# A change to a kernel

A Trainium2 kernel in raw Bass. Each change is traced through the code before it is run; then its result is given, and at the end why.

## The inputs

From the reference program:

~~~python
kernel_name = 'mk_conv_seq_d4_conv_nhwc256_r4_2fbc25'
~~~

The reference program's inputs, by name, type and shape:

~~~text
x: float32 [8, 16, 16, 64]
L0_conv_wq: float32 [64, 8]
L0_conv_bq: float32 [8]
L0_conv_wk: float32 [64, 8]
L0_conv_bk: float32 [8]
L0_conv_wv: float32 [64, 64]
L0_conv_bv: float32 [64]
L1_conv_gn_scale: float32 [64]
L1_conv_gn_bias: float32 [64]
L1_conv_Wq: float32 [64, 64]
L1_conv_bq: float32 [64]
L1_conv_Wk: float32 [64, 64]
L1_conv_bk: float32 [64]
L1_conv_Wv: float32 [64, 64]
L1_conv_bv: float32 [64]
L1_conv_Wo: float32 [64, 64]
L1_conv_bo: float32 [64]
L2_conv_in_proj_w: float32 [192, 64]
L2_conv_in_proj_b: float32 [192]
L2_conv_out_w: float32 [64, 64]
L2_conv_out_b: float32 [64]
L2_conv_w1: float32 [256, 64]
L2_conv_b1: float32 [256]
L2_conv_w2: float32 [64, 256]
L2_conv_b2: float32 [64]
L2_conv_g1: float32 [64]
L2_conv_beta1: float32 [64]
L2_conv_g2: float32 [64]
L2_conv_beta2: float32 [64]
L3_conv_w1: float32 [1, 1, 64, 128]
L3_conv_b1: float32 [128]
L3_conv_g1: float32 [128]
L3_conv_be1: float32 [128]
L3_conv_m1: float32 [128]
L3_conv_v1: float32 [128]
L3_conv_w2: float32 [3, 3, 4, 128]
L3_conv_b2: float32 [128]
L3_conv_g2: float32 [128]
L3_conv_be2: float32 [128]
L3_conv_m2: float32 [128]
L3_conv_v2: float32 [128]
L3_conv_w3: float32 [1, 1, 128, 64]
L3_conv_b3: float32 [64]
~~~

## The kernel

This version passes the check below. Parts that the changes do not touch are left out, as marked.

~~~python
from contextlib import ExitStack
import concourse.bass as bass
from concourse import mybir
F32 = mybir.dt.float32
F32R = mybir.dt.float32r
ALU = mybir.AluOpType
ACT = mybir.ActivationFunctionType
AX = mybir.AxisListType
IMAGES, SIDE, CH = 8, 16, 64
TOK = SIDE * SIDE
PAIRS = IMAGES // 2
GROUPS = PAIRS // 2
BLK = TOK // 128
RC = CH // 8
HEADS, HD = 8, 8
# ... lines 16 to 18 left out
PAD = SIDE + 2
HEX_RUNS = [[(-1, 0), (0, 0), (1, 0)], [(0, -1), (0, 1)], [(1, -1), (-1, 1)]]
NB = sum(len(run) for run in HEX_RUNS)
EPS_GN, EPS_LN, EPS_BN = 1e-6, 1e-5, 1e-3
# ... lines 23 to 30 left out
COL["in_proj_b"] = len(COL)
COL["L2_conv_b1"] = len(COL) + 2
COLS = COL["L2_conv_b1"] + FH
STRIPS, CONV_BLOCKS = 4, CM // 32
# ... lines 35 to 41 stand in the diff
def pack_width(pack):
    return sum(n for _, n in PACKS[pack])
def build(nc, t, out):
    ctx = ExitStack()
    with ctx:
        def sb(name, *shape):
            return ctx.enter_context(nc.sbuf_tensor(name, list(shape), F32))
        def sem(name):
            return ctx.enter_context(nc.semaphore(name))
        low = [ctx.enter_context(nc.psum_tensor(f"bank{i}", [128, 512], F32)) for i in range(6)]
        duo = ctx.enter_context(nc.psum_tensor("duo", [128, 1024], F32))
        bank = [b[:, :] for b in low] + [duo[:, 0:512], duo[:, 512:1024]]
        S_BANK = bank[0:3]
        T_BANK = bank[3:5]
        O_BANK = bank[5]
        W_BANK = bank[6:8]
        CAST_BANKS = [(bank[0], bank[1]), (bank[2], bank[3])]
        D_BANK = bank[4:6]
        head_cast = sb("head_cast", 128, 2 * PAIRS, 128)
# ... lines 61 to 66 stand in the diff
        for p, parts in PACKS.items():
            at = 0
            for name, n in parts:
                table[name] = packed[p][:, at:at + n]
                at += n
        vcol, ident, centre = table["vcol"], table["ident"], table["centre"]
        inT = table["inT_bd"].rearrange("p (k m) -> p k m", k=3)
# ... lines 74 to 77 left out
        wvo1 = sb("wvo1", 128, 128)
# ... lines 79 to 81 left out
        qb8 = sb("qb8", 128, 1)
# ... lines 83 to 92 left out
        probT = sb("probT", 128, 4, BLK, TOK)
        nmax = sb("nmax", 128, 2 * IMAGES, BLK)
        rsum = sb("rsum", 128, 2 * IMAGES, BLK)
        rrec = sb("rrec", 128, 2 * IMAGES, BLK)
# ... lines 97 to 109 stand in the diff
        v1 = sb("v1", 128, PAIRS * BLK, 128)
        zT = sb("zT", 128, PAIRS, TOK)
        q2 = sb("q2", 128, PAIRS, TOK)
# ... lines 113 to 123 stand in the diff
        lnv = sb("lnv", 128, 2, 512)
        rstd = sb("rstd", 128, 2, 512)
        xhat = sb("xhat", 128, 2, 512)
        x1 = sb("x1", 128, GROUPS, 512)
# ... lines 128 to 131 left out
        x3 = sq
        fin = sb("fin", 128, GROUPS, 512)
        x_in = [sem(f"x_in{j}") for j in range(PAIRS)]
        tables_in = {p: sem(f"{p}_in") for p in PACKS}
# ... lines 136 to 141 stand in the diff
        prep_ps = sem("prep_ps")
        prep_sb = sem("prep_sb")
        qk0_ps, q0_sb = sem("qk0_ps"), sem("q0_sb")
        kz0_act, kz0_dve = sem("kz0_act"), sem("kz0_dve")
        v0_ps, v0_sb = sem("v0_ps"), sem("v0_sb")
        scores_ps = sem("scores_ps")
        max_ready = sem("max_ready")
        exp_done = sem("exp_done")
        norm_done = sem("norm_done")
        probT_ps, probT_sb = sem("probT_ps"), sem("probT_sb")
        pv_ps = sem("pv_ps")
        attn_out = sem("attn_out")
        stats_sb, gstats_ps, gstats_sb = sem("stats_sb"), sem("gstats_ps"), sem("gstats_sb")
        gvar_ready, grs_ready = sem("gvar_ready"), sem("grs_ready")
        h_ready = sem("h_ready")
        qkv1_ps, q1_sb, k1_sb, v1_sb = sem("qkv1_ps"), sem("q1_sb"), sem("k1_sb"), sem("v1_sb")
        kv2_border = sem("kv2_border")
# ... lines 159 to 165 stand in the diff
        lnv_sb, rstd_sb = sem("lnv_sb"), sem("rstd_sb")
        xhat_sb, ln_out = sem("xhat_sb"), sem("ln_out")
        ff_ps, ff_act, ff_dve = sem("ff_ps"), sem("ff_act"), sem("ff_dve")
        c1_ps, c1_sb, c2_ps, c2_sb = sem("c1_ps"), sem("c1_sb"), sem("c2_ps"), sem("c2_sb")
        shift_dve, shift_pool = sem("shift_dve"), sem("shift_pool")
        bn_ready = sem("bn_ready")
        c3_ps, fin_sb = sem("c3_ps"), sem("fin_sb")
        def col(name, k=0):
            r = COL[name] + k
            return vcol[:, r:r + 1]
        def hexview(buf, j, run, rows=SIDE, row0=0):
            (q0, r0), (q1_, r1_) = run[0], run[1]
            step = (r1_ - r0) * PAD + (q1_ - q0)
            base = buf[:, j, 1 + r0 + row0:1 + r0 + row0 + rows, 1 + q0:1 + q0 + SIDE]
            a = [list(x) for x in base.ap]
            return bass.AP(tensor=base.tensor, offset=base.offset,
                           ap=[a[0], [step, len(run)]] + a[1:])
        def rep(ap, n):
            a = [list(x) for x in ap.ap]
# ... lines 185 to 192 stand in the diff
            d, f = (slice(1, SIDE), slice(0, SIDE - 1)) if s == 0 else (slice(0, SIDE - 1), slice(1, SIDE))
            return engine.tensor_copy(strips[32 * s:32 * s + 32, c % 2, r, :, 1:1 + SIDE, d],
                                      strips[32:64, c % 2, r, :, 1:1 + SIDE, f])
        @block.sync
        def _(sp):
# ... lines 198 to 206 left out
            sp.wait_ge(stored, 16 * GROUPS)
        @block.gpsimd
        def _(pool):
            g = nc.gpsimd
            g.memset(flat(kz0[:, :, :]), 0.0).then_inc(zeroed, 1)
            g.memset(flat(kz1[:, :, :]), 0.0).then_inc(zeroed, 1)
            g.memset(strips[:, :, :, :, :, :].rearrange("p a b c d e -> p (a b c d e)"), 0.0)\
                .then_inc(zeroed, 1)
            g.memset(flat(head_cast[:, :, :]), 0.0).then_inc(pool_step, 1)
# ... lines 216 to 222 stand in the diff
                .then_inc(consts, 1)
            pool.wait_ge(tables_in["p0"], 16)
            for buf, k in ((k2, 1), (v2, 2)):
                for h in range(GROUPS):
                    g.tensor_scalar(buf[:, 2 * h:2 * h + 2, :, :].rearrange("p a b c -> p (a b c)"),
# ... lines 228 to 247 stand in the diff
                                avprod[:, j % 2, 1:NB - 1:2, :], ALU.add).then_inc(avsum_sb, 1)
            for c in range(4):
                pool.wait_ge(c1_sb, CONV_BLOCKS * (c + 1))
                shift(g, c, 3, 0)
                shift(g, c, 3, 2).then_inc(shift_pool, 1)
        @block.scalar
        def _(act):
# ... lines 255 to 258 left out
            s.activation(qb8[:, :], col("L1_conv_bq"), ACT.Copy, scale=CH ** -0.5).then_inc(qb8_ready, 1)
            act.wait_ge(zeroed, 1)
            for gr in range(GROUPS):
                act.wait_ge(qk0_ps, gr + 1)
                qb, kb, _ = L0_BANKS[gr]
                s.activation(q0[:, gr, :], qb[:, 0:TOK], ACT.Relu, bias=col("L0_conv_bq")).then_inc(q0_sb, 1)
                for n in range(2):
                    h = slice(32 * n, 32 * n + 32)
                    s.activation(kz0[h, 4 * gr + n, :], kb[h, 0:TOK], ACT.Relu,
                                 bias=col("L0_conv_bk")[h]).then_inc(kz0_act, 1)
            def exps(n):
                act.wait_ge(max_ready, n + 1)
                if n >= 3:
                    act.wait_ge(norm_done, BLK * (n - 2))
                for b in range(BLK):
                    s.activation(prob[:, n % 3, b, :], S_BANK[n % 3][:, b * TOK:(b + 1) * TOK], ACT.Exp,
                                 bias=nmax[:, n, b:b + 1], accum_out=rsum[:, n, b:b + 1]).then_inc(exp_done, 1)
            def copy_probT(n):
                act.wait_ge(probT_ps, n + 1)
# ... lines 278 to 318 stand in the diff
                else:
                    act.wait_ge(d_ps, n - 1)
                    act.wait_ge(var_ps, n - 1)
                s.activation(sq[:, n % 2, :], D_BANK[n % 2], ACT.Square, bias=cb[:, n // 2:n // 2 + 1])\
                    .then_inc(sq_sb, 1)
            def inverse_std(n):
                act.wait_ge(var_ps, n + 1)
                s.activation(lnv[:, n % 2, :], bank[6], ACT.Ln, bias=epsln[:, :]).then_inc(lnv_sb, 1)
# ... lines 327 to 329 left out
                s.activation(rstd[:, n % 2, :], lnv[:, n % 2, :], ACT.Exp, scale=-0.5).then_inc(rstd_sb, 1)
            def relu_ff(gr):
                for h in range(FH):
                    m = 4 * gr + 2 * h
                    act.wait_ge(ff_ps, m + 1)
                    s.activation(ffh[:, gr, h, 0, :], bank[m % 4], ACT.Relu,
                                 bias=col("L2_conv_b1", h)).then_inc(ff_act, 1)
            def conv1_out(c):
# ... lines 338 to 343 left out
                for r in range(CONV_BLOCKS):
                    h = slice(32 * r, 32 * r + 32)
                    s.activation(strips[32:64, c % 2, r, :, 1:1 + SIDE, :],
                                 bank[c][h, :].rearrange("p (j a b) -> p j a b", j=2, b=SIDE),
                                 ACT.Relu, bias=bnsh[h, 0:1], scale=bninv[h, 0:1]).then_inc(c1_sb, 1)
# ... lines 349 to 371 left out
        def _(dve):
            v = nc.vector
            step = [0]
            def done(ins):
                step[0] += 1
                ins.then_inc(dve_step, 1)
                dve.wait_ge(dve_step, step[0])
            dve.wait_ge(tables_in["p0"], 16)
            dve.wait_ge(zeroed, 1)
            for gr in range(GROUPS):
                dve.wait_ge(qk0_ps, gr + 1)
                for n in range(2, 4):
                    h = slice(32 * n, 32 * n + 32)
                    v.tensor_scalar(kz0[h, 4 * gr + n, :], L0_BANKS[gr][1][h, 0:TOK],
                                    col("L0_conv_bk")[h], 0.0, ALU.add, ALU.max).then_inc(kz0_dve, 1)
                dve.wait_ge(v0_ps, gr + 1)
                v.tensor_copy(flat(v0[:, 4 * gr:4 * gr + 4, :]), L0_BANKS[gr][2]).then_inc(v0_sb, 1)
            def maxes(n):
                dve.wait_ge(scores_ps, n + 1)
                v.tensor_reduce(nmax[:, n, :], S_BANK[n % 3].rearrange("p (b m) -> p b m", b=BLK),
                                AX.X, ALU.max, negate=True).then_inc(max_ready, 1)
            def normalise(n):
                dve.wait_ge(exp_done, BLK * (n + 1))
# ... lines 395 to 397 left out
                for b in range(BLK):
                    v.tensor_scalar(probn[:, n % 2, b, :], prob[:, n % 3, b, :], rrec[:, n, b:b + 1], None,
                                    ALU.mult).then_inc(norm_done, 1)
            def residual(p):
                j = p % PAIRS
                dve.wait_ge(pv_ps, p + 1)
# ... lines 404 to 445 stand in the diff
                v.tensor_copy(wvo1[:, :], W_BANK[0][:, 0:128])
                v.tensor_copy(outc[:, :], W_BANK[0][:, 128:256])
                v.tensor_copy(flat(w2c[:, :, :]), W_BANK[0][:, 256:384])
                v.tensor_copy(cb[:, 0:2], W_BANK[0][:, 384:386])
                v.tensor_tensor(cb[:, 2:3], W_BANK[0][:, 386:387], col("L1_conv_bo"), ALU.add)\
                    .then_inc(prep_sb, 1)
            def batch_norm_variances():
                for k, nm in enumerate(("L3_conv_v1", "L3_conv_v2")):
                    ins = v.tensor_scalar(bnv[:, k:k + 1], col(nm), EPS_BN, None, ALU.add)
                ins.then_inc(bn_ready, 1)
            def batch_norm():
                dve.wait_ge(bn_ready, 2)
                for k, (gm, b, mn, be) in enumerate((("L3_conv_g1", "L3_conv_b1", "L3_conv_m1", "L3_conv_be1"),
                                                     ("L3_conv_g2", "L3_conv_b2", "L3_conv_m2", "L3_conv_be2"))):
                    v.tensor_tensor(bnv[:, k:k + 1], col(b), col(mn), ALU.subtract)
                    done(v.tensor_tensor(bninv[:, k:k + 1], bnr[:, k:k + 1], col(gm), ALU.mult))
                    ins = v.scalar_tensor_tensor(out=bnsh[:, k:k + 1], in0=bnv[:, k:k + 1],
# ... lines 463 to 538 stand in the diff
                dst, gain, shift = ((x1, "L2_conv_g1", "L2_conv_beta1") if n < 2
                                    else (x2, "L2_conv_g2", "L2_conv_beta2"))
                dve.wait_ge(rstd_sb, n + 1)
                v.scalar_tensor_tensor(out=xhat[:, gr, :], in0=D_BANK[gr], scalar=cb[:, n // 2:n // 2 + 1],
                                       in1=rstd[:, gr, :], op0=ALU.add, op1=ALU.mult).then_inc(xhat_sb, 1)
# ... lines 544 to 546 left out
            def relu_ff(gr):
                for h in range(FH):
                    m = 4 * gr + 2 * h + 1
                    dve.wait_ge(ff_ps, m + 1)
                    v.tensor_scalar(ffh[:, gr, h, 1, :], bank[m % 4], col("L2_conv_b1", h), 0.0,
                                    ALU.add, ALU.max).then_inc(ff_dve, 1)
# ... lines 553 to 577 left out
        def _(pe):
            mm = nc.tensor.matmul
            pe.wait_ge(tables_in["p0"], 16)
            for gr in range(GROUPS):
                v_bank = L0_BANKS[gr][2]
                for j in range(2):
                    pe.wait_ge(x_in[2 * gr + j], 16)
                    for n in range(2):
                        ins = mm(L0_BANKS[gr][n][64 * j:64 * j + 64, 0:TOK],
                                 table["wqk0"][:, 64 * n:64 * n + 64], xT[:, 2 * gr + j, :],
                                 start=True, stop=True)
                ins.then_inc(qk0_ps, 1)
                for j in range(2):
                    for b in range(BLK):
                        ins = mm(v_bank[:, (2 * j + b) * 128:(2 * j + b + 1) * 128],
                                 xT[:, 2 * gr + j, b * 128:b * 128 + 128], table["wv0_bd"],
                                 start=True, stop=True)
                ins.then_inc(v0_ps, 1)
            def scores(n):
                if n >= 3:
                    pe.wait_ge(exp_done, BLK * (n - 2))
                if n < IMAGES:
                    pe.wait_ge(q0_sb, n // 4 + 1)
                    pe.wait_ge(kz0_act, 2 * (n // 4 + 1))
                    pe.wait_ge(kz0_dve, 2 * (n // 4 + 1))
                    if n == 2:
                        pe.wait_ge(v0_sb, 2)
# ... lines 605 to 612 stand in the diff
                             start=True, stop=True)
                ins.then_inc(scores_ps, 1)
            def transposes(n):
                pe.wait_ge(norm_done, BLK * (n + 1))
# ... lines 617 to 622 left out
                for mb in range(BLK):
                    for b in range(BLK):
                        ins = nc.tensor.transpose(T_BANK[n % 2][:, mb * TOK + b * 128:mb * TOK + b * 128 + 128],
                                                  probn[:, n % 2, b, mb * 128:mb * 128 + 128], ident)
                ins.then_inc(probT_ps, 1)
            def attend(p):
                j = p % PAIRS
                pe.wait_ge(probT_sb, 2 * p + 2)
                if p:
                    pe.wait_ge(attn_out, p)
# ... lines 633 to 639 stand in the diff
                        ins = mm(O_BANK[64 * i:64 * i + 64, 0:TOK], val[:, 2 * j + mb, 64 * i:64 * i + 64],
                                 probT[:, (2 * p + i) % 4, mb, :], start=mb == 0, stop=mb == BLK - 1)
                ins.then_inc(pv_ps, 1)
            def prepare():
# ... lines 644 to 649 left out
                for h in range(FH):
                    mm(b[:, 256 + h * CH:256 + h * CH + CH], table["w2"][:, h * 128:h * 128 + 128],
                       centre[:, 0:CH], start=True, stop=True)
# ... lines 653 to 686 stand in the diff
                    for h in range(2):
                        for jp in range(2):
                            row = 64 * h + 32 * jp
                            ins = mm(duo[row:row + 32, k0 * 128:k1 * 128], head_sum[:, 16 - 16 * gr:48 - 16 * gr],
                                     qkprod[:, jp, k0:k1, 128 * h:128 * h + 128],
# ... lines 692 to 750 stand in the diff
                    ins = mm(o, outc[:, :], avsum[:, j % 2, k, :], start=False, stop=k == NB // 2 - 1)
                ins.then_inc(av_used, 1)
            def variance(n):
                pe.wait_ge(sq_sb, n + 1)
                if n:
                    pe.wait_ge(lnv_sb, n)
                mm(bank[6], table["mean64"], sq[:, n % 2, :], start=True, stop=True).then_inc(var_ps, 1)
            def feed_forward1(gr):
                pe.wait_ge(ln_out, gr + 1)
                for h in range(FH):
                    for i in range(2):
# ... lines 762 to 764 left out
                        mm(bank[m % 4], w1T[:, i, h, :], x1[:, gr, :], start=True, stop=True).then_inc(ff_ps, 1)
            def feed_forward2(gr):
                mm(D_BANK[gr], centre, x1[:, gr, :], start=True, stop=False)
                for h in range(FH):
                    pe.wait_ge(ff_act, 2 * gr + h + 1)
                    pe.wait_ge(ff_dve, 2 * gr + h + 1)
                    for i in range(2):
                        ins = mm(D_BANK[gr][64 * i:64 * i + 64, :], w2c[:, h, :], ffh[:, gr, h, i, :],
                                 start=False, stop=h == FH - 1)
                ins.then_inc(d_ps, 1)
            def conv1(c):
# ... lines 776 to 780 left out
                mm(bank[c], c1[:, i, :], x2[:, gr, :], start=True, stop=True).then_inc(c1_ps, 1)
            def conv2(c):
# ... lines 783 to 788 left out
                for ty in range(3):
                    for r in range(CONV_BLOCKS):
                        ins = mm(bank[7 - c % 2][32 * r:32 * r + 32, :], ctap[:, r, ty, :],
                                 strips[:, c % 2, r, :, ty:ty + SIDE, :], start=ty == 0, stop=ty == 2)
                ins.then_inc(c2_ps, 1)
            def conv3(gr):
                for i in range(2):
                    pe.wait_ge(c2_sb, 2 * gr + i + 1)
# ... lines 797 to 811 stand in the diff
            feed_forward1(1)
            variance(2)
            feed_forward2(1)
# ... lines 815 to 826 left out
def packed_inputs(inputs):
    import numpy as np
    f = {k: np.asarray(v) for k, v in inputs.items()}
    part = {name: np.zeros((128, n), np.float32) for p in PACKS.values() for name, n in p}
# ... lines 831 to 863 left out
    for r in range(CONV_BLOCKS):
        for ty in range(3):
            for tx in range(3):
                for g in range(8):
                    at = 32 * (3 * r + ty) + 4 * g
                    m = 32 * r + 4 * g
                    part["ctap"][32 * tx + 4 * g:32 * tx + 4 * g + 4, at:at + 4] = \
                        f["L3_conv_w2"][ty, tx, :, m:m + 4]
# ... lines 872 to 877 stand in the diff
    arrays = {p: np.concatenate([part[name] for name, _ in parts], axis=1) for p, parts in PACKS.items()}
    x = f["x"].reshape(PAIRS, 2, TOK, CH)
    arrays["xT"] = np.ascontiguousarray(x.transpose(1, 3, 0, 2).reshape(128, PAIRS * TOK))
# ... lines 881 to 894 left out
~~~

## The check

Each version is built for the chip and then run in the instruction-level simulator with its race detector on. The run must end, and the outputs must be finite and agree with the reference within bounds. A version can fail by a data race, a semaphore race, a deadlock, NaN or inf, wrong values, a read of memory that it has not written, or a refusal by the build. The simulator fills memory that was never written with NaN and refuses most reads of bytes that still belong to an earlier tile.

## Change 1, to the kernel above

~~~diff
--- before.py
+++ after.py
@@ -35,7 +35,7 @@
 PACKS = {
     "p0": [("wqk0", 128), ("wv0_bd", 128), ("vcol", COLS), ("ident", 128)],
     "p1": [("wq1_bd", 128), ("wk1_bd", 128), ("wv1T_bd", 128), ("wo1_bd", 128), ("pairavg", 128),
-           ("centre", 128)],
+           ("centre", 128), ("pairdiff", 128)],
     "p2": [("inT_bd", 3 * 128), ("outw_bd", 128), ("w1T", 2 * FH * 128), ("w2", DFF),
            ("mean64", 128), ("head_sum", 48), ("c1", 2 * CM), ("ctap", CONV_BLOCKS * 3 * 32), ("c3", CH)],
 }
@@ -61,6 +61,7 @@
         head_cast_r = ctx.enter_context(nc.sbuf_tensor("head_cast_r", [128, 2 * PAIRS, 128], F32R))
         epsln = sb("epsln", 128, 1)
         minus_half = sb("minus_half", 128, 4)
+        epsgn = sb("epsgn", 128, 3)
         zeros = sb("zeros", 128, 2 * PAD * PAD)
         packed = {p: sb(p, 128, pack_width(p)) for p in PACKS}
         table = {}
@@ -97,13 +98,11 @@
         yT = sb("yT", 128, PAIRS, TOK)
         bnst = sb("bnst", 128, PAIRS, 6)
         mv = sb("mv", 128, PAIRS, 2)
-        sq4 = sb("sq4", 128, PAIRS)
-        gmv = sb("gmv", 128, PAIRS, 2)
+        gmv = sb("gmv", 128, PAIRS, 3)
         gvar = sb("gvar", 128, PAIRS)
         grs = sb("grs", 128, PAIRS)
         gsc = sb("gsc", 128, PAIRS)
         gbi = sb("gbi", 128, PAIRS)
-        gtmp = sb("gtmp", 128, PAIRS)
         hT = sb("hT", 128, PAIRS, TOK)
         q1 = sb("q1", 128, PAIRS, TOK)
         kz1 = sb("kz1", 128, IMAGES, TOK)
@@ -113,11 +112,11 @@
         k2 = sb("k2", 128, PAIRS, PAD, PAD)
         v2 = sb("v2", 128, PAIRS, PAD, PAD)
         qkprod = sb("qkprod", 128, 2, NB, TOK)
-        smax = sb("smax", 128, 128)
-        sexp = sb("sexp", 128, NB, 128)
-        att = sb("att", 128, NB, 128)
-        att_hi = ctx.enter_context(nc.sbuf_tensor("att_hi", [128, NB, 128], F32R))
-        att_lo = ctx.enter_context(nc.sbuf_tensor("att_lo", [128, NB, 128], F32R))
+        smax = sb("smax", 128, 2, 64)
+        sexp = sb("sexp", 128, 2, NB, 64)
+        att = sb("att", 128, 2, NB, 64)
+        att_hi = ctx.enter_context(nc.sbuf_tensor("att_hi", [128, 2, NB, 64], F32R))
+        att_lo = ctx.enter_context(nc.sbuf_tensor("att_lo", [128, 2, NB, 64], F32R))
         avsum = sb("avsum", 128, 2, NB // 2, TOK)
         avprod = qkprod
         sq = sb("sq", 128, 2, 512)
@@ -136,6 +135,7 @@
         stored = sem("stored")
         zeroed = sem("zeroed")
         consts = sem("consts")
+        eps_ready = sem("eps_ready")
         pool_step = sem("pool_step")
         dve_step = sem("dve_step")
         qb8_ready = sem("qb8_ready")
@@ -159,7 +159,8 @@
         qkv2_ps, q2_sb, k2_sb, v2_sb = sem("qkv2_ps"), sem("q2_sb"), sem("k2_sb"), sem("v2_sb")
         prod_dve, prod_pool = sem("prod_dve"), sem("prod_pool")
         hexs_ps, cast_r = sem("hexs_ps"), sem("cast_r")
-        hex_shift, hex_exp, att_ready = sem("hex_shift"), sem("hex_exp"), sem("att_ready")
+        hex_shift, hex_exp = sem("hex_shift"), sem("hex_exp")
+        att_f32, att_upper, att_lower = sem("att_f32"), sem("att_upper"), sem("att_lower")
         cast_ps, avprod_sb, avsum_sb = sem("cast_ps"), sem("avprod_sb"), sem("avsum_sb")
         av_used = sem("av_used")
         d_ps, sq_sb, var_ps = sem("d_ps"), sem("sq_sb"), sem("var_ps")
@@ -185,8 +186,11 @@
             return bass.AP(tensor=ap.tensor, offset=ap.offset, ap=[a[0], [0, n]] + a[1:])
         block = ctx.enter_context(nc.Block())
         NATT = 2 * IMAGES
-        SLOTS = NATT + 4
+        SLOTS = NATT + 7
         L0_BANKS = [(bank[6], bank[7], bank[5]), (bank[3], bank[4], bank[2])]
+        PROJ2 = [(bank[6], bank[7], bank[6])] * 2 + [(bank[1], bank[2], bank[0])] * 2
+        UNITS = [(0, 0), (1, 0), (0, 1), (1, 1), (2, 0), (3, 0), (2, 1), (3, 1)]
+        LAST_UNIT = [3, 4, 7, 8]
         def flat(ap):
             return ap.rearrange("p a b -> p (a b)")
         def shift(engine, c, r, s):
@@ -216,7 +220,9 @@
             g.memset(minus_half[:, :], -0.5).then_inc(pool_step, 1)
             g.memset(epsln[:, :], EPS_LN).then_inc(pool_step, 1)
             g.memset(zeros[:, :], 0.0).then_inc(pool_step, 1)
-            pool.wait_ge(pool_step, 4)
+            g.memset(epsgn[:, :], 0.0).then_inc(pool_step, 1)
+            pool.wait_ge(pool_step, 5)
+            g.memset(epsgn[:, 1:2], EPS_GN).then_inc(eps_ready, 1)
             v = head_cast[:, :, :].rearrange("p u (a b) -> p u a b", b=HD)
             g.affine_select(out=v, in_=v, compare_op=ALU.not_equal, fill=1.0, base=0,
                             pattern=[[-16, 2 * PAIRS], [-1, 16], [0, HD]], channel_multiplier=1)\
@@ -228,20 +234,20 @@
                                     zeros[:, :], col("in_proj_b", k), None, ALU.add).then_inc(kv2_border, 1)
             pool.wait_ge(bn_ready, 1)
             g.tensor_tensor(bnr[:, :], bnv[:, :], minus_half[:, 0:2], ALU.pow).then_inc(bn_ready, 1)
-            for gr in range(GROUPS):
-                pool.wait_ge(gvar_ready, gr + 1)
-                g.tensor_tensor(grs[:, 2 * gr:2 * gr + 2], gvar[:, 2 * gr:2 * gr + 2],
-                                minus_half[:, 0:2], ALU.pow).then_inc(grs_ready, 1)
             for j in range(PAIRS):
-                pool.wait_ge(q2_sb, j // 2 + 1)
-                pool.wait_ge(k2_sb, j // 2 + 1)
+                pool.wait_ge(gvar_ready, j + 1)
+                g.tensor_tensor(grs[:, j:j + 1], gvar[:, j:j + 1], minus_half[:, 0:1], ALU.pow)\
+                    .then_inc(grs_ready, 1)
+            for j in range(PAIRS):
+                pool.wait_ge(q2_sb, j + 1)
+                pool.wait_ge(k2_sb, j + 1)
                 if j == 2:
                     pool.wait_ge(hexs_ps, 1)
                 q = rep(q2[:, j, :].rearrange("p (a b) -> p a b", b=SIDE), 2)
                 g.tensor_tensor(qkprod[:, j % 2, 5:7, :].rearrange("p k (a b) -> p k a b", b=SIDE),
                                 q, hexview(k2, j, HEX_RUNS[2]), ALU.mult).then_inc(prod_pool, 1)
             for j in range(PAIRS):
-                pool.wait_ge(avprod_sb, 2 * j + 2)
+                pool.wait_ge(avprod_sb, LAST_UNIT[j])
                 if j >= 2:
                     pool.wait_ge(av_used, j - 1)
                 g.tensor_tensor(avsum[:, j % 2, :, :], avprod[:, j % 2, 0:NB - 1:2, :],
@@ -278,41 +284,45 @@
                 if n >= 4:
                     act.wait_ge(pv_ps, n // 2 - 1)
                 s.activation(flat(probT[:, n % 4, :, :]), T_BANK[n % 2], ACT.Copy).then_inc(probT_sb, 1)
-            def keys_queries1(gr):
-                if gr == 0:
+            def keys_queries1(j):
+                if j == 0:
                     act.wait_ge(qb8_ready, 1)
                     act.wait_ge(zeroed, 2)
-                act.wait_ge(qkv1_ps, 3 * gr + 1)
-                s.activation(flat(q1[:, 2 * gr:2 * gr + 2, :]), W_BANK[0],
-                             ACT.Identity, bias=qb8[:, :], scale=CH ** -0.5).then_inc(q1_sb, 1)
-                act.wait_ge(qkv1_ps, 3 * gr + 2)
+                act.wait_ge(qkv1_ps, 3 * j + 1)
+                s.activation(q1[:, j, :], W_BANK[0][:, 0:TOK], ACT.Identity, bias=qb8[:, :],
+                             scale=CH ** -0.5).then_inc(q1_sb, 1)
+                act.wait_ge(qkv1_ps, 3 * j + 2)
                 for i in range(2):
                     h = slice(64 * i, 64 * i + 64)
-                    s.activation(kz1[h, 4 * gr + i:4 * gr + i + 3:2, :],
-                                 W_BANK[1][h, :].rearrange("p (a b) -> p a b", a=2), ACT.Identity,
+                    s.activation(kz1[h, 2 * j + i, :], W_BANK[1][h, 0:TOK], ACT.Identity,
                                  bias=col("L1_conv_bk")[h]).then_inc(k1_sb, 1)
-            def keys_queries2(gr, banks):
+            def keys_queries2(j):
                 act.wait_ge(kv2_border, 4)
-                act.wait_ge(qkv2_ps, 3 * gr + 1)
-                s.activation(flat(q2[:, 2 * gr:2 * gr + 2, :]), banks[0],
-                             ACT.Identity, bias=col("in_proj_b", 0)).then_inc(q2_sb, 1)
-                act.wait_ge(qkv2_ps, 3 * gr + 2)
-                s.activation(k2[:, 2 * gr:2 * gr + 2, 1:1 + SIDE, 1:1 + SIDE],
-                             banks[1].rearrange("p (j a b) -> p j a b", j=2, b=SIDE),
+                act.wait_ge(qkv2_ps, 3 * j + 1)
+                s.activation(q2[:, j, :], PROJ2[j][0][:, 0:TOK], ACT.Identity, bias=col("in_proj_b", 0))\
+                    .then_inc(q2_sb, 1)
+                act.wait_ge(qkv2_ps, 3 * j + 2)
+                s.activation(k2[:, j, 1:1 + SIDE, 1:1 + SIDE],
+                             PROJ2[j][1][:, 0:TOK].rearrange("p (a b) -> p a b", b=SIDE),
                              ACT.Identity, bias=col("in_proj_b", 1)).then_inc(k2_sb, 1)
             for n in range(SLOTS):
                 if n < NATT:
                     exps(n)
                 if 2 <= n < NATT + 2:
                     copy_probT(n - 2)
-                if n in (7, 11):
-                    keys_queries1(n // 4 - 1)
-                if n == 15:
-                    keys_queries2(0, W_BANK)
-            keys_queries2(1, S_BANK)
-            act.wait_ge(hex_shift, 1)
-            s.activation(flat(sexp[:, :, :]), flat(sexp[:, :, :]), ACT.Exp, scale=float(HD) ** -0.5)\
-                .then_inc(hex_exp, 1)
+                if n in (6, 8, 10, 12):
+                    keys_queries1(n // 2 - 3)
+                if n in (13, 15, 17, 19):
+                    if n == 13:
+                        s.preload_act_table_set("natural_log_exp_and_others")
+                    keys_queries2((n - 13) // 2)
+            for c in range(2):
+                act.wait_ge(hex_shift, c + 1)
+                s.activation(flat(sexp[:, c, :, :]), flat(sexp[:, c, :, :]), ACT.Exp,
+                             scale=float(HD) ** -0.5).then_inc(hex_exp, 1)
+            for c in range(2):
+                act.wait_ge(att_f32, c + 1)
+                s.activation(flat(att_hi[:, c, :, :]), flat(att[:, c, :, :]), ACT.Copy).then_inc(att_upper, 1)
             def squares(n):
                 if n < 2:
                     act.wait_ge(av_used, 2 * n + 2)
@@ -404,42 +414,32 @@
                 bias, src, dst = (col("L0_conv_bv"), xT, yT) if p < PAIRS else (cb[:, 2:3], yT, zT)
                 v.scalar_tensor_tensor(out=dst[:, j, :], in0=O_BANK[:, 0:TOK], scalar=bias, in1=src[:, j, :],
                                        op0=ALU.add, op1=ALU.add).then_inc(attn_out, 1)
-            def stats(gr):
-                dve.wait_ge(attn_out, 2 * gr + 2)
-                pr = slice(2 * gr, 2 * gr + 2)
-                for f, o, i in ((v.bn_stats, bnst, yT), (v.bn_aggr, mv, bnst)):
-                    for j in (2 * gr, 2 * gr + 1):
-                        f(o[:, j, :], i[:, j, :]).then_inc(dve_step, 1)
-                    step[0] += 2
-                    dve.wait_ge(dve_step, step[0])
-                done(v.tensor_tensor(sq4[:, pr], mv[:, pr, 0], mv[:, pr, 0], ALU.mult))
-                v.tensor_tensor(mv[:, pr, 1], mv[:, pr, 1], sq4[:, pr], ALU.add).then_inc(stats_sb, 1)
-            def group_variance(gr):
-                pr = slice(2 * gr, 2 * gr + 2)
-                dve.wait_ge(gstats_ps, gr + 1)
-                v.tensor_copy(flat(gmv[:, pr, :]), W_BANK[0][:, 0:4]).then_inc(gstats_sb, 1)
-                dve.wait_ge(gstats_sb, gr + 1)
-                done(v.tensor_tensor(gtmp[:, pr], gmv[:, pr, 0], gmv[:, pr, 0], ALU.mult))
-                v.scalar_tensor_tensor(out=gvar[:, pr], in0=gmv[:, pr, 1], scalar=EPS_GN, in1=gtmp[:, pr],
-                                       op0=ALU.add, op1=ALU.subtract).then_inc(gvar_ready, 1)
-            def group_norm(gr):
-                pr = slice(2 * gr, 2 * gr + 2)
-                dve.wait_ge(grs_ready, gr + 1)
-                done(v.tensor_scalar(gsc[:, pr], grs[:, pr], col("L1_conv_gn_scale"), None, ALU.mult))
-                done(v.tensor_tensor(gtmp[:, pr], gmv[:, pr, 0], gsc[:, pr], ALU.mult))
-                done(v.tensor_scalar(gbi[:, pr], gtmp[:, pr], -1.0, col("L1_conv_gn_bias"),
-                                     ALU.mult, ALU.add))
-                for j in (2 * gr, 2 * gr + 1):
-                    v.tensor_scalar(hT[:, j, :], yT[:, j, :], gsc[:, j:j + 1], gbi[:, j:j + 1],
-                                    ALU.mult, ALU.add).then_inc(h_ready, 1)
-            def values1(gr):
-                dve.wait_ge(qkv1_ps, 3 * gr + 3)
-                v.tensor_copy(flat(v1[:, 4 * gr:4 * gr + 4, :]), W_BANK[0]).then_inc(v1_sb, 1)
-            def values2(gr, b):
+            def stats(j):
+                dve.wait_ge(attn_out, j + 1)
+                done(v.bn_stats(bnst[:, j, :], yT[:, j, :]))
+                v.bn_aggr(mv[:, j, :], bnst[:, j, :]).then_inc(stats_sb, 1)
+            def group_variance(j):
+                dve.wait_ge(gstats_ps, j + 1)
+                dve.wait_ge(eps_ready, 1)
+                v.tensor_tensor(gmv[:, j, :], W_BANK[0][:, 0:3], epsgn[:, :], ALU.add).then_inc(gstats_sb, 1)
+                dve.wait_ge(gstats_sb, j + 1)
+                v.scalar_tensor_tensor(out=gvar[:, j:j + 1], in0=gmv[:, j, 2:3], scalar=gmv[:, j, 2:3],
+                                       in1=gmv[:, j, 1:2], op0=ALU.mult, op1=ALU.add).then_inc(gvar_ready, 1)
+            def group_norm(j):
+                dve.wait_ge(grs_ready, j + 1)
+                done(v.tensor_scalar(gsc[:, j:j + 1], grs[:, j:j + 1], col("L1_conv_gn_scale"), None, ALU.mult))
+                done(v.scalar_tensor_tensor(out=gbi[:, j:j + 1], in0=gmv[:, j, 0:1], scalar=gsc[:, j:j + 1],
+                                            in1=col("L1_conv_gn_bias"), op0=ALU.mult, op1=ALU.subtract))
+                v.tensor_scalar(hT[:, j, :], yT[:, j, :], gsc[:, j:j + 1], gbi[:, j:j + 1],
+                                ALU.mult, ALU.subtract).then_inc(h_ready, 1)
+            def values1(j):
+                dve.wait_ge(qkv1_ps, 3 * j + 3)
+                v.tensor_copy(flat(v1[:, 2 * j:2 * j + 2, :]), W_BANK[0][:, 0:TOK]).then_inc(v1_sb, 1)
+            def values2(j):
                 dve.wait_ge(kv2_border, 4)
-                dve.wait_ge(qkv2_ps, 3 * gr + 3)
-                v.tensor_scalar(v2[:, 2 * gr:2 * gr + 2, 1:1 + SIDE, 1:1 + SIDE],
-                                b.rearrange("p (j a b) -> p j a b", j=2, b=SIDE),
+                dve.wait_ge(qkv2_ps, 3 * j + 3)
+                v.tensor_scalar(v2[:, j, 1:1 + SIDE, 1:1 + SIDE],
+                                PROJ2[j][2][:, 0:TOK].rearrange("p (a b) -> p a b", b=SIDE),
                                 col("in_proj_b", 2), None, ALU.add).then_inc(v2_sb, 1)
             def prepared():
                 dve.wait_ge(prep_ps, 1)
@@ -463,76 +463,78 @@
                                                  scalar=bninv[:, k:k + 1], in1=col(be),
                                                  op0=ALU.mult, op1=ALU.add)
                 ins.then_inc(bn_ready, 1)
-            def key_products(gr):
-                for j in (2 * gr, 2 * gr + 1):
-                    dve.wait_ge(q2_sb, gr + 1)
-                    dve.wait_ge(k2_sb, gr + 1)
-                    if gr:
-                        dve.wait_ge(hexs_ps, gr)
-                    k0 = 0
-                    for run in HEX_RUNS[:2]:
-                        q = rep(q2[:, j, :].rearrange("p (a b) -> p a b", b=SIDE), len(run))
-                        ins = v.tensor_tensor(qkprod[:, j % 2, k0:k0 + len(run), :]
-                                              .rearrange("p k (a b) -> p k a b", b=SIDE),
-                                              q, hexview(k2, j, run), ALU.mult)
-                        k0 += len(run)
-                    ins.then_inc(prod_dve, 1)
+            def key_products(j):
+                dve.wait_ge(q2_sb, j + 1)
+                dve.wait_ge(k2_sb, j + 1)
+                if j == 2:
+                    dve.wait_ge(hexs_ps, 1)
+                k0 = 0
+                for run in HEX_RUNS[:2]:
+                    q = rep(q2[:, j, :].rearrange("p (a b) -> p a b", b=SIDE), len(run))
+                    ins = v.tensor_tensor(qkprod[:, j % 2, k0:k0 + len(run), :]
+                                          .rearrange("p k (a b) -> p k a b", b=SIDE),
+                                          q, hexview(k2, j, run), ALU.mult)
+                    k0 += len(run)
+                ins.then_inc(prod_dve, 1)
             for n in range(SLOTS):
                 if n < NATT:
                     maxes(n)
-                if n in (7, 11):
-                    group_variance(n // 4 - 1)
-                if n in (8, 12):
-                    values1(n // 4 - 2)
-                if n >= 4 and n % 2 == 0:
+                if n in (5, 7, 9, 11):
+                    group_variance((n - 5) // 2)
+                if n in (7, 9, 11, 13):
+                    values1((n - 7) // 2)
+                if n in (14, 16, 18, 20):
+                    values2((n - 14) // 2)
+                if 4 <= n < NATT + 4 and n % 2 == 0:
                     residual((n - 4) // 2)
-                if n in (6, 10):
-                    stats((n - 6) // 4)
+                if n in (4, 6, 8, 10):
+                    stats((n - 4) // 2)
                 if 1 <= n <= NATT:
                     normalise(n - 1)
-                if n in (7, 11):
-                    group_norm(n // 4 - 1)
+                if n in (5, 7, 9, 11):
+                    group_norm((n - 5) // 2)
+                if n in (14, 16, 18, 20):
+                    key_products((n - 14) // 2)
+                if n == 2:
+                    batch_norm_variances()
                 if n == 3:
-                    batch_norm_variances()
-                if n == 4:
                     prepared()
-                if n == 9:
-                    v.tensor_copy(flat(head_cast_r[:, :, :]), flat(head_cast[:, :, :])).then_inc(cast_r, 1)
                 if n == 13:
                     batch_norm()
-                if n == 16:
-                    values2(0, W_BANK[0])
-                    key_products(0)
-            values2(1, S_BANK[2])
-            key_products(1)
+                if n == 15:
+                    v.tensor_copy(flat(head_cast_r[:, :, :]), flat(head_cast[:, :, :])).then_inc(cast_r, 1)
             dve.wait_ge(hexs_ps, GROUPS)
-            sc = duo[:, 0:NB * 128]
-            done(v.tensor_reduce(smax[:, :], sc.rearrange("p (k n) -> p n k", k=NB), AX.X, ALU.max))
-            v.tensor_tensor(sexp[:, :, :], sc.rearrange("p (k n) -> p k n", k=NB), rep(smax[:, :], NB),
-                            ALU.subtract).then_inc(hex_shift, 1)
-            dve.wait_ge(hex_exp, 1)
-            done(v.tensor_reduce(smax[:, :], sexp[:, :, :].rearrange("p k n -> p n k"), AX.X, ALU.add))
-            done(v.reciprocal(smax[:, :], smax[:, :]))
-            for k0, k1 in ((0, 3), (3, NB)):
-                done(v.tensor_tensor(att[:, k0:k1, :], sexp[:, k0:k1, :], rep(smax[:, :], k1 - k0), ALU.mult))
-                done(v.tensor_copy(att_hi[:, k0:k1, :], att[:, k0:k1, :]))
-                v.tensor_tensor(att_lo[:, k0:k1, :], att[:, k0:k1, :], att_hi[:, k0:k1, :].bitcast(F32),
-                                ALU.subtract).then_inc(att_ready, 1)
+            sc = duo[:, 0:NB * 128].rearrange("p (k c n) -> p c k n", k=NB, c=2)
+            for c in range(2):
+                done(v.tensor_reduce(smax[:, c, :], sc[:, c, :, :].rearrange("p k n -> p n k"), AX.X, ALU.max))
+                v.tensor_tensor(sexp[:, c, :, :], sc[:, c, :, :], rep(smax[:, c, :], NB),
+                                ALU.subtract).then_inc(hex_shift, 1)
+            for c in range(2):
+                dve.wait_ge(hex_exp, c + 1)
+                done(v.tensor_reduce(smax[:, c, :], sexp[:, c, :, :].rearrange("p k n -> p n k"), AX.X, ALU.add))
+                done(v.reciprocal(smax[:, c, :], smax[:, c, :]))
+                v.tensor_tensor(att[:, c, :, :], sexp[:, c, :, :], rep(smax[:, c, :], NB), ALU.mult)\
+                    .then_inc(att_f32, 1)
+                dve.wait_ge(att_upper, c + 1)
+                v.tensor_tensor(att_lo[:, c, :, :], att[:, c, :, :], att_hi[:, c, :, :].bitcast(F32),
+                                ALU.subtract).then_inc(att_lower, 1)
             for m in range(2 * PAIRS):
-                j, h = m // 2, m % 2
-                if j >= 2 and h == 0:
+                j, c = UNITS[m]
+                if m >= 4 and c == 0:
                     dve.wait_ge(av_used, j - 1)
                     dve.wait_ge(avsum_sb, j - 1)
                 dve.wait_ge(cast_ps, m + 1)
-                k0 = 0
-                for n, run in enumerate(HEX_RUNS):
-                    src, off = (CAST_BANKS[m % 2][0], 0) if n == 0 else (CAST_BANKS[m % 2][1], (k0 - 3) * 128)
-                    ins = v.tensor_tensor(
-                        avprod[:, j % 2, k0:k0 + len(run), 128 * h:128 * h + 128]
-                        .rearrange("p k (a b) -> p k a b", b=SIDE),
-                        src[:, off:off + 128 * len(run)].rearrange("p (k a b) -> p k a b", k=len(run), b=SIDE),
-                        hexview(v2, j, run, SIDE // 2, SIDE // 2 * h), ALU.mult)
-                    k0 += len(run)
+                for h in range(2):
+                    k0 = 0
+                    src = CAST_BANKS[m % 2][h][:, 0:NB * 64].rearrange("p (k a b) -> p k a b", k=NB, b=SIDE)
+                    for run in HEX_RUNS:
+                        k1 = k0 + len(run)
+                        ins = v.tensor_tensor(
+                            avprod[:, j % 2, k0:k1, 128 * h + 64 * c:128 * h + 64 * c + 64]
+                            .rearrange("p k (a b) -> p k a b", b=SIDE),
+                            src[:, k0:k1, :, :], hexview(v2, j, run, SIDE // 4, SIDE // 2 * h + SIDE // 4 * c),
+                            ALU.mult)
+                        k0 = k1
                 ins.then_inc(avprod_sb, 1)
             def layer_norm(n):
                 gr = n % 2
@@ -605,8 +607,8 @@
                     q, k = q0[:, n // 4, :], kz0[:, n, :]
                 else:
                     m = n - IMAGES
-                    pe.wait_ge(q1_sb, m // 4 + 1)
-                    pe.wait_ge(k1_sb, 2 * (m // 4 + 1))
+                    pe.wait_ge(q1_sb, m // 2 + 1)
+                    pe.wait_ge(k1_sb, 2 * (m // 2 + 1))
                     q, k = q1[:, m // 2, :], kz1[:, m, :]
                 for b in range(BLK):
                     ins = mm(S_BANK[n % 3][:, b * TOK:(b + 1) * TOK], q[:, b * 128:b * 128 + 128], k,
@@ -633,7 +635,7 @@
                 if p < PAIRS:
                     val = v0
                 else:
-                    pe.wait_ge(v1_sb, j // 2 + 1)
+                    pe.wait_ge(v1_sb, j + 1)
                     val = v1
                 for mb in range(BLK):
                     for i in range(2):
@@ -653,34 +655,48 @@
                 for k, name in enumerate(("L2_conv_out_b", "L2_conv_b2")):
                     mm(b[:, 384 + k:385 + k], centre, col(name), start=True, stop=True)
                 mm(b[:, 386:387], table["wo1_bd"], col("L1_conv_bv"), start=True, stop=True).then_inc(prep_ps, 1)
-            def group_stats(gr):
-                pe.wait_ge(stats_sb, gr + 1)
-                if gr == 0:
+            def group_stats(j):
+                pe.wait_ge(stats_sb, j + 1)
+                if j == 0:
                     pe.wait_ge(prep_sb, 1)
                     pe.wait_ge(kz0_act, 2)
                     pe.wait_ge(kz0_dve, 2)
                 else:
-                    pe.wait_ge(v1_sb, gr)
-                mm(W_BANK[0][:, 0:4], table["pairavg"], flat(mv[:, 2 * gr:2 * gr + 2, :]),
-                   start=True, stop=True).then_inc(gstats_ps, 1)
-            def project1(gr):
-                pe.wait_ge(h_ready, 2 * gr + 2)
-                h2 = flat(hT[:, 2 * gr:2 * gr + 2, :])
-                mm(W_BANK[0], table["wq1_bd"], h2, start=True, stop=True).then_inc(qkv1_ps, 1)
-                if gr:
-                    pe.wait_ge(k1_sb, 2 * gr)
-                mm(W_BANK[1], table["wk1_bd"], h2, start=True, stop=True).then_inc(qkv1_ps, 1)
-            def project1_values(gr):
-                pe.wait_ge(q1_sb, gr + 1)
-                for j in range(2):
-                    for b in range(BLK):
-                        ins = mm(W_BANK[0][:, (2 * j + b) * 128:(2 * j + b + 1) * 128],
-                                 hT[:, 2 * gr + j, b * 128:b * 128 + 128], wvo1[:, :], start=True, stop=True)
+                    pe.wait_ge(v1_sb, j)
+                mm(W_BANK[0][:, 0:2], table["pairavg"], mv[:, j, :], start=True, stop=True)
+                mm(W_BANK[0][:, 2:3], table["pairdiff"], mv[:, j, 0:1], start=True, stop=True)\
+                    .then_inc(gstats_ps, 1)
+            def project1(j):
+                pe.wait_ge(h_ready, j + 1)
+                mm(W_BANK[0][:, 0:TOK], table["wq1_bd"], hT[:, j, :], start=True, stop=True).then_inc(qkv1_ps, 1)
+                if j:
+                    pe.wait_ge(k1_sb, 2 * j)
+                mm(W_BANK[1][:, 0:TOK], table["wk1_bd"], hT[:, j, :], start=True, stop=True).then_inc(qkv1_ps, 1)
+            def project1_values(j):
+                pe.wait_ge(q1_sb, j + 1)
+                for b in range(BLK):
+                    ins = mm(W_BANK[0][:, b * 128:b * 128 + 128],
+                             hT[:, j, b * 128:b * 128 + 128], wvo1[:, :], start=True, stop=True)
                 ins.then_inc(qkv1_ps, 1)
-            def project2(gr, k, b):
-                mm(b, inT[:, k, :], flat(zT[:, 2 * gr:2 * gr + 2, :]), start=True, stop=True)\
-                    .then_inc(qkv2_ps, 1)
+            def project2(j, k):
+                if k == 0:
+                    pe.wait_ge(attn_out, PAIRS + j + 1)
+                    if j == 0:
+                        pe.wait_ge(v1_sb, PAIRS)
+                        pe.wait_ge(k1_sb, 2 * PAIRS)
+                    if j == 2:
+                        pe.wait_ge(exp_done, BLK * NATT)
+                    if j % 2:
+                        pe.wait_ge(v2_sb, j)
+                if k == 1 and j % 2:
+                    pe.wait_ge(k2_sb, j)
+                if k == 2:
+                    pe.wait_ge(q2_sb, j + 1)
+                mm(PROJ2[j][k][:, 0:TOK], inT[:, k, :], zT[:, j, :], start=True, stop=True).then_inc(qkv2_ps, 1)
             def head_sums(gr):
+                if gr == 0:
+                    pe.wait_ge(v2_sb, 2)
+                    pe.wait_ge(k2_sb, 2)
                 pe.wait_ge(prod_dve, 2 * gr + 2)
                 pe.wait_ge(prod_pool, 2 * gr + 2)
                 for k0, k1 in ((0, 4), (4, NB)):
@@ -692,59 +708,49 @@
                                      start=gr == 0, stop=gr == GROUPS - 1)
                 ins.then_inc(hexs_ps, 1)
             for n in range(SLOTS):
-                if n in (7, 11):
-                    group_stats(n // 4 - 1)
+                if n in (5, 7, 9, 11):
+                    group_stats((n - 5) // 2)
                 if n < NATT:
                     scores(n)
-                if n in (8, 12):
-                    project1_values(n // 4 - 2)
-                if n >= 4 and n % 2 == 0:
+                if n in (7, 9, 11, 13):
+                    project1_values((n - 7) // 2)
+                if 4 <= n < NATT + 4 and n % 2 == 0:
                     attend((n - 4) // 2)
+                if n in (6, 8, 10, 12):
+                    project1((n - 6) // 2)
+                if n in (13, 15, 17, 19):
+                    project2((n - 13) // 2, 0)
+                    project2((n - 13) // 2, 1)
                 if 2 <= n < NATT + 2:
                     transposes(n - 2)
-                if n == 3:
+                if n == 2:
                     prepare()
-                if n in (7, 11):
-                    project1(n // 4 - 1)
-                if n == 15:
-                    pe.wait_ge(attn_out, PAIRS + 2)
-                    pe.wait_ge(v1_sb, 2)
-                    project2(0, 0, W_BANK[0])
-                    pe.wait_ge(k1_sb, 4)
-                    project2(0, 1, W_BANK[1])
-                if n == 16:
-                    pe.wait_ge(q2_sb, 1)
-                    project2(0, 2, W_BANK[0])
-            pe.wait_ge(attn_out, PAIRS + 4)
-            pe.wait_ge(exp_done, BLK * NATT)
-            for k in range(3):
-                project2(1, k, S_BANK[k])
-            pe.wait_ge(v2_sb, 1)
-            pe.wait_ge(k2_sb, 1)
-            head_sums(0)
+                if n in (14, 16, 18, 20):
+                    project2((n - 14) // 2, 2)
+                if n == 17:
+                    head_sums(0)
             head_sums(1)
             def cast(m):
-                j, h = m // 2, m % 2
+                j, c = UNITS[m]
                 if m == 0:
                     pe.wait_ge(cast_r, 1)
-                    pe.wait_ge(k2_sb, 2)
-                    pe.wait_ge(q2_sb, 2)
-                    pe.wait_ge(v2_sb, 2)
+                    pe.wait_ge(k2_sb, PAIRS)
+                    pe.wait_ge(v2_sb, PAIRS)
                     pe.wait_ge(probT_sb, NATT)
                 if m >= 2:
                     pe.wait_ge(avprod_sb, m - 1)
-                w = head_cast_r[:, 4 * h + 2 * (j % 2) + j // 2, :]
-                for n, (k0, k1) in enumerate(((0, 3), (3, NB))):
-                    if m == 0:
-                        pe.wait_ge(att_ready, n + 1)
+                if m in (0, 2):
+                    pe.wait_ge(att_lower, c + 1)
+                for h in range(2):
+                    w = head_cast_r[:, 4 * h + 2 * (j % 2) + j // 2, :]
                     for a in (att_hi, att_lo):
-                        ins = mm(CAST_BANKS[m % 2][n][:, 0:(k1 - k0) * 128], w, a[:, k0:k1, :],
+                        ins = mm(CAST_BANKS[m % 2][h][:, 0:NB * 64], w, flat(a[:, c, :, :]),
                                  start=a is att_hi, stop=a is att_lo)
                 ins.then_inc(cast_ps, 1)
             def out_proj(j):
                 o = D_BANK[j // 2][:, TOK * (j % 2):TOK * (j % 2) + TOK]
                 mm(o, centre, zT[:, j, :], start=True, stop=False)
-                pe.wait_ge(avprod_sb, 2 * j + 2)
+                pe.wait_ge(avprod_sb, LAST_UNIT[j])
                 mm(o, outc[:, :], avprod[:, j % 2, NB - 1, :], start=False, stop=False)
                 pe.wait_ge(avsum_sb, j + 1)
                 for k in range(NB // 2):
@@ -797,15 +803,17 @@
                     ins = mm(D_BANK[gr][64 * i:64 * i + 64, :], table["c3"], c2out[:, gr, i, :],
                              start=True, stop=True)
                 ins.then_inc(c3_ps, 1)
-            cast(0)
-            cast(1)
-            for j in range(PAIRS):
-                if j + 1 < PAIRS:
-                    cast(2 * j + 2)
-                    cast(2 * j + 3)
-                if j == 2:
-                    variance(0)
-                out_proj(j)
+            for m in range(4):
+                cast(m)
+            cast(4)
+            out_proj(0)
+            cast(5)
+            out_proj(1)
+            cast(6)
+            cast(7)
+            variance(0)
+            out_proj(2)
+            out_proj(3)
             feed_forward1(0)
             variance(1)
             feed_forward2(0)
@@ -872,6 +880,7 @@
     eye = np.eye(128, dtype=np.float32)
     part["ident"][:, :] = eye
     part["pairavg"][:, :] = np.kron(np.eye(64), np.full((2, 2), 0.5))
+    part["pairdiff"][:, :] = np.kron(np.eye(64), np.array([[0.5, -0.5], [-0.5, 0.5]]))
     part["mean64"][:, :] = np.kron(np.eye(2), np.full((64, 64), 1.0 / CH))
     part["centre"][:, :] = np.eye(128) - np.kron(np.eye(2), np.full((64, 64), 1.0 / CH))
     part["head_sum"][:, 16:32] = np.kron(np.eye(16), np.ones((HD, 1)))
~~~

### Trace

1. The diff, in order:
- PACKS p1 gains "pairdiff" (128 columns). SBUF gains epsgn [128,3]. sq4 and gtmp go, and gmv becomes 3 wide.
- smax, sexp, att, att_hi and att_lo are re-laid as two halves of 64.
- Semaphores eps_ready, att_f32, att_upper and att_lower arrive; att_ready goes.
- SLOTS goes from 20 to 23; PROJ2, UNITS and LAST_UNIT are new.
- Pool: epsgn memsets, grs per pair, q2/k2 waits per pair, avprod_sb waits through LAST_UNIT.
- ACT: layer 1 and 2 projections per pair at new slots, a table preload, two-half exps, and the att_hi cast.
- DVE: stats, group_variance, group_norm, values1, values2 and key_products per pair; softmax by halves; avprod by UNITS.
- PE: score waits, group_stats, project1, project1_values and project2 per pair, a new slot table, cast and out_proj order.
- Host: pairdiff is filled.

2. epsgn. Pool issues `g.memset(epsgn[:, :], 0.0).then_inc(pool_step, 1)`, the fifth increment after head_cast, minus_half, epsln and zeros. Then it runs `pool.wait_ge(pool_step, 5)`, then the memset of column 1 with eps_ready. Could the two overlapping memsets race? The wait for 5 needs all five increments, so the first has completed. DVE reads epsgn after `dve.wait_ge(eps_ready, 1)`.

3. Arithmetic of the group norm. pairavg on mv gives the mean average and the variance average; pairdiff on column 0 gives d = ±(m0-m1)/2. gmv becomes [mean, var+eps, d], and gvar = d*d + var + eps, the variance of a two-channel group. gbi = mean*gsc - bias and hT = y*gsc - gbi, so the signs agree. Column 2's matmul starts a second group in the same bank. The Trainium skill's page on PSUM says that first_mm clears bits and not data, so columns 0 and 1 survive.

4. Slots 0 to 4. PE slot 2 runs scores(2), transposes(0), prepare(). bank[6] was read by the q0 activation, and scores(0) had already waited for q0_sb 1. The opening lines of prepare() are left out. DVE slot 3 runs prepared(), raising prep_sb to 1. PE slot 4 runs attend(0), so pv_ps is 1; DVE slot 4 runs residual(0), so attn_out is 1, then stats(0), so stats_sb is 1. No cycle up to here.

5. Slot 5. PE: group_stats(0) waits stats_sb 1, prep_sb 1, kz0_act 2 and kz0_dve 2, all reachable, and gives gstats_ps 1. Then scores(5) waits exp_done 6, which exps(0..2) supply. DVE: maxes(5), group_variance(0) raises gvar_ready to 1, Pool gives grs_ready 1, and group_norm(0) gives h_ready 1.

6. Slot 6. PE: scores(6), attend(1), then project1(0) waits h_ready 1 and raises qkv1_ps to 1 and 2, then transposes(4). ACT: keys_queries1(0) waits for qkv1_ps 1 and 2 and raises q1_sb to 1, k1_sb to 2. DVE: residual(1) gives attn_out 2 and stats(1) gives stats_sb 2. values1 is not called at slot 6. End state: qkv1_ps = 2, v1_sb = 0.

7. Slot 7 on PE, in the order of the code: `if n in (5, 7, 9, 11): group_stats((n - 5) // 2)` comes first, so j = 1. It waits stats_sb 2, which is met. It then takes the else branch, `pe.wait_ge(v1_sb, j)`, needing v1_sb >= 1. Who raises v1_sb? `values1(j)` on DVE, whose call for j = 0 is at slot 7 (`if n in (7, 9, 11, 13): values1((n - 7) // 2)`). It begins with `dve.wait_ge(qkv1_ps, 3 * j + 3)`, that is 3.

8. Could qkv1_ps reach 3 before PE passes that wait? project1(0) gave two increments. The third is the one in `project1_values(0)`, called by PE at slot 7, after group_stats(1) and scores(7) in the same queue. The next project1, project1(1), is at slot 8, later still. So PE waits for v1_sb 1, values1(0) waits for qkv1_ps 3, and the increment to 3 sits behind PE's own wait. This is a cycle.

9. Is the cycle closed on DVE too? Before values1(0), DVE slot 7 runs maxes(7), which waits scores_ps 8. PE has issued scores 0 to 6, giving 7; scores(7) follows the blocked group_stats(1). DVE is therefore stuck even one instruction earlier. ACT slot 7 waits max_ready 8 and stops as well. Pool waits gvar_ready 2, since group_variance(1) on DVE is behind maxes(7).

10. Check against the old table, to see that the count was read right. Formerly group_stats(1) ran at slot 11, project1_values(0) at slot 8 and values1(0) at slot 8, so `v1_sb >= 1` was met three slots ahead. Now group_stats(j) for j >= 1 sits at slot 2j+5, the same slot as project1_values(j-1) at 2(j-1)+7 = 2j+5, and ahead of it in the body. The clash holds for j = 1, 2 and 3; the first stops the run.

11. Remaining places, briefly. UNITS gives the last unit of pairs 0..3 as indices 2, 3, 6, 7, so LAST_UNIT [3,4,7,8] agrees. CAST_BANKS hold NB*64 = 448 columns, within 512. head_sums(0) waits v2_sb 2 and k2_sb 2 before writing duo, which is W_BANK; values2(1) at slot 16 precedes it at 17. att_lo reads att_hi after att_upper, and cast waits att_lower. UNITS m=4 and m=6 have c == 0 and take the reuse waits for pairs 2 and 3. None of these is met before slot 7.

12. Weighing. No race or bad value is seen in slots 0 to 6, and the stop at slot 7 depends on no timing: one queue waits for work placed behind it. The forecast is a deadlock, with PE held in group_stats(1) on v1_sb >= 1.

Verdict before the run: it deadlocks (chance of passing: 3 in 100).

### Result

The version deadlocked.

~~~text
DeadlockException: Deadlock detected!
simulate(): machine quiescent with 17 timeline(s) still parked — deadlock:
  Core 0: DVE waits for PE, PE waits for DVE.
  Core 0: DVE is stuck at I-460 (TensorReduce, kernel.py:401): scores_ps (Sem122) is 7 and must be >= 8. PE I-923 (Matmult, kernel.py:614) would add 1, but comes 5 instructions after I-916, where PE is stuck; 8 more instructions would add to it.
  Core 0: PE is stuck at I-916 (Matmult, kernel.py:666): v1_sb (Sem139) is 0 and must be >= 1. DVE I-467 (TensorCopy, kernel.py:437) would add 1, but comes 4 instructions after I-460, where DVE is stuck; 3 more instructions would add to it.
  Core 0: SP is stuck at I-58 (DMACopy, kernel.py:210): fin_sb (Sem176) is 0 and must be >= 1. DVE I-775 (TensorScalarPtr, kernel.py:566) would add 1, but comes 202 instructions after I-460, where DVE is stuck; 1 more instruction would add to it.
  Core 0: PL is stuck at
~~~

## Trying a fix

Steps 7 to 9 found this. PE I-916 is `group_stats(1)` on v1_sb 0; DVE I-460 is `maxes(7)` on scores_ps 7. Both queues need reordering: scores and values must precede the next statistics, guarding `W_BANK[0]`, for pairs 1 to 3. The message is cut at PL.

~~~diff
--- before.py
+++ after.py
@@ -480,8 +480,8 @@
                 if n < NATT:
                     maxes(n)
+                if n in (7, 9, 11, 13):
+                    values1((n - 7) // 2)
                 if n in (5, 7, 9, 11):
                     group_variance((n - 5) // 2)
-                if n in (7, 9, 11, 13):
-                    values1((n - 7) // 2)
                 if n in (14, 16, 18, 20):
                     values2((n - 14) // 2)
@@ -709,10 +709,10 @@
                 ins.then_inc(hexs_ps, 1)
             for n in range(SLOTS):
-                if n in (5, 7, 9, 11):
-                    group_stats((n - 5) // 2)
                 if n < NATT:
                     scores(n)
                 if n in (7, 9, 11, 13):
                     project1_values((n - 7) // 2)
+                if n in (5, 7, 9, 11):
+                    group_stats((n - 5) // 2)
                 if 4 <= n < NATT + 4 and n % 2 == 0:
                     attend((n - 4) // 2)
~~~

At slot 7 scores(7) releases maxes(7), project1_values(0) brings qkv1_ps to 3, and values1(0) raises v1_sb before group_stats(1) needs it; group_variance(1) follows. Slots 9 and 11 repeat this. Every wait on bank reuse stays. Counts through slot 20 and the unit order traced without another cycle. The remaining risk is a hidden race or a refusal in the later code, such as the table preload or the cast on ACT. Chance of passing: 85 in 100.

The patched version passed the check.

The run confirms the cause and the forecast: the patched version passed, though it was not run on a chip. The patch cures the fault on both queues and keeps every wait on `W_BANK[0]`. It gives up the early issue of `group_stats` at slots 5, 7, 9 and 11, now behind `scores` and, from slot 7, `project1_values`. The PE and DVE moves were not run apart. No other place needs mending.

## Why change 1 failed

The deciding rule comes from the code and the message: an engine held at a wait does not reach later increments in its own stream. Before the change, `project1_values(0)` and `values1(0)` ran at slot 8 and `group_stats(1)` at slot 11, which kept the order. The Trainium skill's page on debugging hangs lists an unsatisfiable set of semaphore waits as a cause of a hang. A chip would therefore hang too (not run).

The trace in hindsight. Steps 7 to 9 decided it. Step 11 is false where it says "UNITS m=4 and m=6 have c == 0": m = 4 is (2, 0) and m = 5 is (3, 0), while m = 6 is (2, 1). The waits for pairs 2 and 3 are therefore taken at m = 4 and m = 5. Step 4 left the opening of `prepare()` open; the first run settles that it was passed, since PE stopped later. The trace named no second fault, and the patched version showed none. The trace did not note that `group_variance(1)` ahead of `values1(0)` closes a further ring on DVE: it waits for gstats_ps 2, which `group_stats(1)` gives only once v1_sb is 1. For the same reason step 9's "even one instruction earlier" is wrong, since `group_variance(1)` stands between `maxes(7)` and `values1(0)`.

To carry over. When a change moves per-group stages of several engines to new slots, list for each slot each engine's calls in body order, and check that each wait's increment does not sit behind that wait on its own queue, directly or through another engine.
